# A change to a kernel

A Trainium2 kernel in raw Bass. Each change is traced through the code before it is run; then its result is given, and at the end why.

## The inputs

From the reference program:

~~~python
kernel_name = 'mk_metaformer_d1_conv_nhwc128_r4_91893a'
_drawn_inputs = setup_inputs
def setup_inputs(seed: int=0):
    np.random.seed(seed)
    _w = jnp.asarray
    def _rec_inputs():
        import jax
        import jax.numpy as jnp
        _gk = jax.random.key(seed)
        x = -7.109e-05 + 0.9999 * jax.random.normal(jax.random.fold_in(_gk, 1), (32, 32, 32, 32), jnp.float32)
        return x
    x = _rec_inputs()
    def _L0_conv_setup():
        import jax, jax.numpy as jnp
        import numpy as np
        B, H, W, C = (32, 32, 32, 32)
        key = jax.random.key(seed)
        k1, k2 = jax.random.split(key)
        x = jax.random.normal(k1, (B, H, W, C), dtype=jnp.float32)
        W_sel = jax.random.normal(k2, (C, 4), dtype=jnp.float32) * 0.05
        b_sel = jnp.zeros((4,), dtype=jnp.float32)
        return {'x': x, 'W_sel': W_sel, 'b_sel': b_sel}
    _L0_conv_all = _L0_conv_setup()
    _L0_conv_in = {k: v for k, v in _L0_conv_all.items() if k in ('W_sel', 'b_sel')}
    del _L0_conv_all
    def _L0_ffn_setup():
        import jax, jax.numpy as jnp
        import numpy as np
        B, S, D, E, H, O, K = (128, 512, 32, 16, 128, 32, 8)
        key = jax.random.key(seed)
        k0, k1, k2, k3 = jax.random.split(key, 4)
        x = jax.random.normal(k0, (B, S, D), dtype=jnp.float32)
        gate_w = jax.random.normal(k1, (E, D), dtype=jnp.float32) * (1.0 / np.sqrt(D))
        gate_b = jnp.zeros((E,), dtype=jnp.float32)
        weight1 = jax.random.uniform(k2, (E, D + 1, H), dtype=jnp.float32, minval=-1.0, maxval=1.0) * (1.0 / np.sqrt(D + 1))
        weight2 = jax.random.uniform(k3, (E, H + 1, O), dtype=jnp.float32, minval=-1.0, maxval=1.0) * (1.0 / np.sqrt(H + 1))
        return {'x': x, 'gate_w': gate_w, 'gate_b': gate_b, 'weight1': weight1, 'weight2': weight2}
    _L0_ffn_all = _L0_ffn_setup()
    _L0_ffn_in = {k: v for k, v in _L0_ffn_all.items() if k in ('gate_w', 'gate_b', 'weight1', 'weight2')}
    del _L0_ffn_all
    return {'x': x, 'L0_conv_W_sel': _L0_conv_in['W_sel'], 'L0_conv_b_sel': _L0_conv_in['b_sel'], 'L0_ffn_gate_w': _L0_ffn_in['gate_w'], 'L0_ffn_gate_b': _L0_ffn_in['gate_b'], 'L0_ffn_weight1': _L0_ffn_in['weight1'], 'L0_ffn_weight2': _L0_ffn_in['weight2']}
def setup_inputs(seed=0):
    import zlib
    import numpy as np
    out = dict(_drawn_inputs(seed))
    spreads = {'L0_conv_b_sel': (0.0, 0.1), 'L0_ffn_gate_b': (0.0, 0.1)}
    factors = {'L0_conv_W_sel': 8.0, 'L0_ffn_gate_w': 8.0, 'L0_ffn_weight1': 8.0, 'L0_ffn_weight2': 8.0}
    for name, (base, spread) in spreads.items():
        noise = np.random.default_rng([zlib.crc32(name.encode()), seed]).standard_normal(out[name].shape)
        drawn = base * np.exp(spread * noise) if base else spread * noise
        out[name] = jnp.asarray(drawn.astype(out[name].dtype))
    for name, factor in factors.items():
        out[name] = (out[name] * factor).astype(out[name].dtype)
    return out
~~~

## The kernel

This version passes the check below. Parts that the changes do not touch are left out, as marked.

~~~python
from contextlib import ExitStack
import concourse.bass as bass
from concourse import mybir
ALU = mybir.AluOpType
ACT = mybir.ActivationFunctionType
AX = mybir.AxisListType
F32 = mybir.dt.float32
P = 128
BANK = 512
TOPK = 8
ROTS = 4
EPS_IN = 1e-6
EPS_TOK = 1e-5
class Links:
    def __init__(self, eng, sem, per):
        self.eng, self.sem, self.per = eng, sem, per
    def begin(self, n):
        self.base, self.i = n * self.per, 0
    def then(self, ins):
        self.i += 1
        ins.then_inc(self.sem, 1)
        self.eng.wait_ge(self.sem, self.base + self.i)
    def end(self):
        assert self.i == self.per, (self.i, self.per)
def reach(eng, sem, value):
    if value > 0:
        eng.wait_ge(sem, value)
# ... lines 28 to 37 left out
):
    B, HH, WW, C = x.shape
    E, _, H = weight1.shape
    O = weight2.shape[2]
    S = HH * WW
    Q = HH // 2
    T = 2
    K = Q // T
    HB = B // 2
    GB = 4
    NG = B // GB
    HG = HB // GB
    NP = NG // 2
    PB = 2 * GB
    NC = 4
    CK = K // NC
    NCH = 2 * NC
# ... lines 55 to 61 stand in the diff
        def sem(name):
            return ctx.enter_context(nc.semaphore(name))
# ... lines 64 to 70 stand in the diff
        centre = sb("centre", [P, P])
        own_slot = sb("own_slot", [P, PB, O])
        tile_of = sb("tile_of", [P, T, Q])
# ... lines 74 to 76 left out
        eps_in = sb("eps_in", [P, 1])
# ... lines 78 to 90 left out
        w1_raw = sb("w1_raw", [P, E // RB, H])
        w1 = sb("w1", [P, E // RB, H])
        b1 = sb("b1", [E, H])
# ... lines 94 to 100 stand in the diff
        sum1 = sb("sum1", [P, K, B])
        mean = sb("mean", [P, K, B])
        mean_sq = sb("mean_sq", [P, K, B])
        ssum1 = sb("ssum1", [P, K, B])
        var1 = sb("var1", [P, K, B])
        ln1 = sb("ln1", [P, K, B])
        r1 = sb("r1", [P, K, B])
        h1 = sb("h1", [P, K, B])
        n1 = sb("n1", [P, 2, K, B])
        rstd1 = sb("rstd1", [P, K, B])
# ... lines 111 to 115 left out
        r2 = sb("r2", [P, K, B])
        h2 = sb("h2", [P, K, B])
        n2 = sb("n2", [P, 2, K, B])
        rstd2 = sb("rstd2", [P, K, B])
# ... lines 120 to 136 left out
        slots = sb("slots", [P, NP, RB, C])
        slots_c = sb("slots_c", [P, E, B])
        hidden = sb("hidden", [H, E, B])
# ... lines 140 to 145 stand in the diff
        masks = sem("masks_made")
        fills = sem("fills_made")
        setup_link = sem("setup_link")
# ... lines 149 to 155 left out
        sum1_ready = sem("sum1_ready")
# ... lines 157 to 160 left out
        ssum1_ready = sem("ssum1_ready")
        var1_ready = sem("var1_ready")
# ... lines 163 to 169 stand in the diff
        rot_link = sem("rot_link")
        rot_shifted = sem("rot_shifted")
# ... lines 172 to 176 left out
        x1_ready = sem("x1_ready")
        square2_ready = sem("square2_ready")
        ssum2_ready = sem("ssum2_ready")
        stat2_link = sem("stat2_link")
        var2_ready = sem("var2_ready")
# ... lines 182 to 188 stand in the diff
        max_link = sem("max_link")
        neg_max_ready = sem("neg_max_ready")
# ... lines 191 to 194 left out
        picked_ready = sem("picked_ready")
# ... lines 196 to 205 left out
        spread_ready = sem("spread_ready")
        scattered = sem("scattered")
        added = sem("added")
        stored = sem("stored")
# ... lines 210 to 250 stand in the diff
            def constants():
                sp.dma_start(wsel[:], W_sel.unsqueeze(0).broadcast_to([GB, C, ROTS])).then_inc(c_loaded, 16)
                sp.dma_start(bsel[:], b_sel.rearrange("(a k) -> a k", a=1).broadcast_to([P, ROTS])
# ... lines 254 to 256 left out
                sp.dma_start(b2_rows[:], weight2[:, H, :]).then_inc(c_loaded, 16)
# ... lines 258 to 260 left out
            def expert_weights():
                by_row = weight1[:, 0:C, :].rearrange("(k r) c h -> r c k h", r=RB)
                for r in range(RB):
# ... lines 264 to 282 stand in the diff
            link.begin(0)
            link.then(pool.memset(ident[:], 0.0))
            link.then(pool.memset(same_image[:], 1.0))
# ... lines 286 to 293 left out
            link.then(pool.affine_select(out=own_slot[:], in_=own_slot[:], compare_op=ALU.is_ge, fill=0.0,
                                         base=0, pattern=[[-E, PB], [0, O]], channel_multiplier=1))
            link.end()
# ... lines 297 to 326 stand in the diff
                stat2_l.begin(g)
                stat2_l.then(pool.tensor_scalar(group(msq2, g), group(ssum2, g), 1.0 / C, 0.0,
                                                ALU.mult, ALU.add))
                stat2_l.then(pool.tensor_tensor(group(vraw2, g), group(msq2, g), group(mean_sq, g),
                                                ALU.subtract))
# ... lines 332 to 365 stand in the diff
            def square_input(c):
# ... lines 367 to 382 stand in the diff
                act.activation(psum[:, ROT + h, EXP_AT:EXP_AT + n],
                               psum[:, ROT + h, SHIFT_AT:SHIFT_AT + n], ACT.Exp).then_inc(rot_exp_ready, 1)
# ... lines 385 to 391 stand in the diff
                act.wait_ge(ln2_link, 2 * g + 1)
                act.activation(group(r2, g), group(ln2, g), ACT.Exp, scale=-0.5).then_inc(ln2_link, 1)
                act.wait_ge(ln2_link, 2 * g + 2)
                act.activation(group(h2, g), group(r2, g), ACT.Square, scale=0.5 ** 0.5).then_inc(r2_ready, 1)
            def keep_t(g):
                for half in range(2):
                    act.wait_ge(turned, turn_no("t", g, half) + 1)
                    reach(act, logits_done, 2 * (g - 2) + half + 1)
                    act.activation(t_chan[:, g % 2, half * BANK:half * BANK + BANK],
                                   psum[:, TURN + half], ACT.Copy).then_inc(turn_kept, 1)
            def keep_take(q):
                reach(act, gathered, q - 1)
                for half in range(2):
                    act.wait_ge(turned, turn_no("take", q, half) + 1)
                    act.activation(take_tok[:, q % 2, half * 4:half * 4 + 4].rearrange("p k r -> p (k r)"),
                                   psum[:, TURN + half], ACT.Copy).then_inc(turn_kept, 1)
            def exp_rows(q):
                act.wait_ge(neg_max_ready, q + 1)
                rows_q = psum[:, ROWS:ROWS + 2].rearrange("p s k -> p (s k)")
                act.activation(rows_q, rows_q, ACT.Exp, bias=neg_max[:, q:q + 1],
                               accum_out=den[:, q:q + 1]).then_inc(prob_ready, 1)
                act.activation(top_e[:, q], top[:, q], ACT.Exp, bias=neg_max[:, q:q + 1]
                               ).then_inc(prob_ready, 1)
            def keep_w1():
                act.wait_ge(w1_centred, 1)
                act.activation(w1[:].rearrange("p k h -> p (k h)"), psum[:, ROT], ACT.Copy
                               ).then_inc(w1_ready, 1)
            def hidden_units(w):
                lo, hi = WAVES[w]
                n = (hi - lo) * PB
                act.wait_ge(hidden_done, w + 1)
                act.activation(hidden[:, :, lo * PB:hi * PB],
# ... lines 424 to 486 stand in the diff
            gate_l = Links(dve, gate_link, 3)
            rot_l = Links(dve, rot_link, 2)
            weight_l = Links(dve, weight_link, 2)
            max_l = Links(dve, max_link, 2)
            def make_tables():
# ... lines 492 to 508 left out
                for q in range(ROTS):
                    at = slice(n * q, n * q + n)
                    dve.tensor_copy(bsel_turn[at], bsel_win[at, 3 - q:7 - q]).then_inc(tables, 1)
# ... lines 512 to 517 left out
            def gate_rows_ready():
# ... lines 519 to 527 left out
            def keep_gate():
                dve.wait_ge(gate_turned, 1)
# ... lines 530 to 540 stand in the diff
                dve.tensor_tensor(
                    wsel_rhs[:, h].rearrange("p j b k -> p j (b k)"),
                    psum[:, ROT + h, POOLED_AT:POOLED_AT + HG].unsqueeze(2).broadcast_to([P, HG, GB * WIN]),
                    wsel_own[:].rearrange("p b k -> p (b k)").unsqueeze(1).broadcast_to([P, HG, GB * WIN]),
                    ALU.mult).then_inc(wsel_rhs_ready, 1)
# ... lines 546 to 568 left out
            def mix_turns(g):
# ... lines 570 to 572 left out
                at = WEIGHT_AT + n * j
                dve.tensor_tensor(
# ... lines 575 to 577 left out
                    same_tile[:].rearrange("p q t h -> p q (t h)").unsqueeze(1)
                    .broadcast_to([P, GB, ROTS, m]), ALU.mult).then_inc(mix_ready, 1)
            def add_turns(g):
# ... lines 581 to 589 stand in the diff
            def max_rows(q):
                dve.wait_ge(logits_done, 4 * q + 4)
                max_l.begin(q)
                max_l.then(dve.max(top[:, q], psum[:, ROWS:ROWS + 2].rearrange("p s k -> p (s k)")))
                max_l.then(dve.tensor_tensor(gb_max[:, q:q + 1], top[:, q, 0:1], gateb[:], ALU.add))
                max_l.end()
                dve.tensor_tensor(neg_max[:, q:q + 1], gateb[:], gb_max[:, q:q + 1], ALU.subtract
                                  ).then_inc(neg_max_ready, 1)
            def pick_rows(q):
# ... lines 599 to 604 left out
                dve.tensor_tensor(picked[:, q], prob, rest[:], ALU.subtract).then_inc(picked_ready, 1)
# ... lines 606 to 608 left out
            def keep_slots(q):
# ... lines 610 to 614 left out
                dve.scalar_tensor_tensor(
                    slots[:, q], psum[:, GATH, C:2 * C].unsqueeze(1).broadcast_to([P, RB, C]),
                    par_rden[:, q, 1:2], slot_half[:, q].unsqueeze(1).broadcast_to([P, RB, C]),
                    ALU.mult, ALU.add).then_inc(slots_ready, 1)
            def keep_turned_slots(q):
                dve.wait_ge(slots_turned, q + 1)
                dve.tensor_tensor(slots_c[:, :, q * PB:q * PB + PB].rearrange("p (k r) b -> p k r b", r=RB),
                                  psum[:, ROT, 0:P].rearrange("p (b k r) -> p k r b", r=RB, b=PB),
                                  same_image[:].rearrange("p (r c) -> p c r", c=C)[:, 0].unsqueeze(1)
                                  .unsqueeze(3).broadcast_to([P, E // RB, RB, PB]), ALU.mult
                                  ).then_inc(slots_c_ready, 1)
            def bias_out(w):
                lo, hi = WAVES[w]
                n = (hi - lo) * PB
                dve.wait_ge(slot_out_done, w + 1)
                dve.tensor_tensor(slot_out[:, lo * PB:hi * PB],
                                  psum[0:O, OUTS[w], 0:E * n].rearrange("p (e b) -> p b e", b=n),
                                  b2[:].unsqueeze(1).broadcast_to([O, n, E]), ALU.add
                                  ).then_inc(slot_out_ready, 1)
            def spread_out(w):
                lo, hi = WAVES[w]
                dve.wait_ge(slot_out_turned, w + 1)
                for q in range(lo, hi):
                    dve.scalar_tensor_tensor(
                        spread[:, q], psum[:, BACK[w], q * O:q * O + O].unsqueeze(1).broadcast_to([P, PB, O]),
                        rden[:, q:q + 1], own_slot[:], ALU.mult, ALU.mult).then_inc(spread_ready, 1)
            def add_slots(lo, hi):
# ... lines 642 to 724 stand in the diff
                pe.wait_ge(masks, 1)
                pe.wait_ge(gate_diag_ready, 1)
                pe.transpose(psum[:, CONV, 0:GB * E], gate_diag[:].rearrange("p b c -> p (b c)"),
                             ident[0:GB * E, 0:GB * E])
                pe.transpose(psum[0:O, CONV + 1, 0:E], b2_rows[:], ident[0:E, 0:E]
# ... lines 730 to 736 stand in the diff
                    for s in range(CK):
                        mm = pe.matmul(psum[:, ROT + h, POOLED_AT + j:POOLED_AT + j + 1],
                                       group(ys, h * HG + j)[:, CK * i + s].rearrange("p b c -> p (b c)"), ones[:, 0:1],
                                       start=(i + j + s == 0), stop=(i == NC - 1 and s == CK - 1),
                                       skip_group_check=True)
                mm.then_inc(pooled, 1)
            def rot_select(h):
# ... lines 744 to 746 left out
                for q in range(ROTS):
                    mm = pe.matmul(psum[n * q:n * q + n, ROT + h, LOGIT_AT:LOGIT_AT + HB * ROTS], ones[:],
                                   v[:, :, 3 - q:7 - q], start=True, stop=True)
                mm.then_inc(rot_logits, 1)
            def turn_images(g):
                pe.wait_ge(mix_ready, g + 1)
                pe.wait_ge(gate_ready, 2)
                for half in range(2):
                    reach(pe, x1_ready, 2 * (g - 1) + half + 1)
                    for i in range(2):
                        b = GB * g + 2 * half + i
                        mm = pe.matmul(psum[:, CONV + half, i * K * C:(i + 1) * K * C], mix[:, b],
# ... lines 759 to 765 stand in the diff
                        mm = pe.transpose(psum[:, TURN + half, i * P:i * P + P],
                                          group(ys, g)[:, 4 * half + i].rearrange("p b c -> p (b c)"), ident[:])
                    mm.then_inc(turned, 1)
            def gate_logits(g):
                reach(pe, picked_ready, g // 2)
                m = GB * E
                for half in range(2):
                    pe.wait_ge(turn_kept, turn_no("t", g, half) + 1)
                    pe.matmul(psum[m * (g % 2):m * (g % 2) + m, ROWS + half], gate_cols[:],
                              t_chan[:, g % 2, half * BANK:half * BANK + BANK], start=True, stop=True
                              ).then_inc(logits_done, 1)
            def turn_take(q):
                pe.wait_ge(picked_ready, q + 1)
                for half in range(2):
                    reach(pe, turn_kept, turn_no("take", q, half) - 1)
                    for i in range(4):
                        s = 4 * half + i
                        mm = pe.transpose(psum[:, TURN + half, i * P:i * P + P],
                                          picked[:, q, s * P:s * P + P], ident[:])
                    mm.then_inc(turned, 1)
            def gather(q):
                pe.wait_ge(turn_kept, turn_no("take", q, 1) + 1)
                pe.wait_ge(mix_ready, NG)
                reach(pe, slots_ready, q)
                m = P // ROTS
                for s in range(K):
                    for j in range(ROTS):
                        b = q * PB + 2 * j
                        mm = pe.matmul(psum[m * j:m * j + m, GATH, 0:2 * C], take_tok[:, q % 2, s, m * j:m * j + m],
                                       ys[:, s, b:b + 2], start=(s == 0), stop=(s == K - 1),
                                       skip_group_check=True)
                mm.then_inc(gathered, 1)
            def centre_w1():
                pe.wait_ge(w_loaded, 16 * (RB + 2))
                pe.wait_ge(tables, 3 * ROTS + 1)
                pe.wait_ge(mix_ready, HG)
                pe.matmul(psum[:, ROT], centre[:], w1_raw[:].rearrange("p k h -> p (k h)"), start=True,
                          stop=True).then_inc(w1_centred, 1)
            def turn_slots(q):
# ... lines 805 to 811 stand in the diff
            def hidden_units(w):
                lo, hi = WAVES[w]
# ... lines 814 to 819 left out
                for k in range(E // RB):
                    mm = pe.matmul(psum[:, HID[w], k * RB * n:(k + 1) * RB * n], w1[:, k],
                                   slots_c[:, k * RB:(k + 1) * RB, lo * PB:hi * PB],
                                   start=False, stop=(k == E // RB - 1), skip_group_check=True)
                mm.then_inc(hidden_done, 1)
            def slot_outputs(w):
# ... lines 826 to 828 left out
                pe.wait_ge(x1_ready, 2 * NG)
                for e in range(E):
                    mm = pe.matmul(psum[0:O, OUTS[w], e * n:e * n + n], w2[:, e], hidden[:, e, lo * PB:hi * PB],
                                   start=True, stop=True)
                mm.then_inc(slot_out_done, 1)
            def turn_outputs(w):
                lo, hi = WAVES[w]
                pe.wait_ge(slot_out_ready, w + 1)
                if w == 1:
                    pe.wait_ge(slots_ready, NP)
                for q in range(lo, hi):
                    mm = pe.transpose(psum[:, BACK[w], q * O:q * O + O],
                                      slot_out[:, q * PB:q * PB + PB].rearrange("p b e -> p (b e)"),
                                      ident[0:O, 0:O])
                mm.then_inc(slot_out_turned, 1)
# ... lines 844 to 915 stand in the diff
    import numpy as _np
    import concourse.bacc as _bacc
# ... lines 918 to 931 left out
~~~

## The check

Each version is built for the chip and then run in the instruction-level simulator with its race detector on. The run must end, and the outputs must be finite and agree with the reference within bounds. A version can fail by a data race, a semaphore race, a deadlock, NaN or inf, wrong values, a read of memory that it has not written, or a refusal by the build. The simulator fills memory that was never written with NaN and refuses most reads of bytes that still belong to an earlier tile. The race detector takes semaphore waits and drains, with what follows from them, as order. Queue order serves between TensorE's matmuls and transposes, except in the row-tile case below; on another engine it does not order a compute instruction's write after an earlier compute instruction's read, whatever the distance. It also counts as data races, when nothing orders them, two engines on one PSUM bank and 32-partition quadrant, reads included; two matmuls from different row tiles of one tiling mode into one bank and quadrant; and two Pool instructions in which different Q7 cores both read or both write the same 16 partitions, the cores being counted from each operand's start partition. A wait on an engine's compute instruction covers its earlier compute instructions. Most reads of SBUF or PSUM bytes last written under another tensor's name are refused, padding included.

## Change 1, to the kernel above

~~~diff
--- before.py
+++ after.py
@@ -55,7 +55,7 @@
     RB = P // C
     WIN = 2 * ROTS - 1
     assert (HH, WW, C, E, H, O, K) == (32, 32, 32, 16, 128, 32, 8) and PB * E == P
-    WAVES = [(0, 3), (3, 4)]
+    WAVES = [(0, 2), (2, 4)]
     with ExitStack() as ctx:
         def sb(name, shape):
             return ctx.enter_context(nc.sbuf_tensor(name, shape, F32))
@@ -64,7 +64,6 @@
         psum = ctx.enter_context(nc.psum_tensor("psum", [P, 8, BANK], F32))
         CONV, TURN, ROWS, ROT, GATH = 0, 2, 4, 6, 7
         HID, OUTS, BACK = (ROT, TURN), (CONV, TURN + 1), (CONV + 1, GATH)
-        SUM_BANKS = (ROWS, ROWS + 1, CONV, CONV + 1)
         POOLED_AT, LOGIT_AT, SHIFT_AT, EXP_AT, WEIGHT_AT = 0, 64, 128, 192, 256
         ident = sb("ident", [P, P])
         same_image = sb("same_image", [P, P])
@@ -94,7 +93,7 @@
         w2 = sb("w2", [H, E, O])
         b2_rows = sb("b2_rows", [E, O])
         b2 = sb("b2", [O, E])
-        xs = sb("xs", [P, K, B, C])
+        xs = sb("xs", [P, B, K, C])
         ys = sb("ys", [P, K, B, C])
         square1 = sb("square1", [P, 2, CK, HB, C])
         square2 = sb("square2", [P, 2, K, GB, C])
@@ -140,6 +139,7 @@
         slot_out = sb("slot_out", [O, B, E])
         spread = sb("spread", [P, NP, PB, O])
         x_loaded = [sem(f"x_chunk_{c}_loaded") for c in range(NCH)]
+        first_loaded = [sem(f"first_quadrant_{i}_loaded") for i in range(4)]
         c_loaded = sem("constants_loaded")
         w_loaded = sem("expert_weights_loaded")
         mask_link = sem("mask_link")
@@ -163,7 +163,9 @@
         ln1_link = sem("ln1_link")
         r1_ready = sem("r1_ready")
         norm1_link = sem("norm1_link")
-        y_ready = sem("y_ready")
+        rstd1_ready = sem("rstd1_ready")
+        y_by_pool = sem("y_by_pool")
+        y_by_dve = sem("y_by_dve")
         pooled = sem("pooled")
         wsel_rhs_ready = sem("wsel_rhs_ready")
         rot_logits = sem("rot_logits")
@@ -182,7 +184,9 @@
         ln2_link = sem("ln2_link")
         r2_ready = sem("r2_ready")
         norm2_link = sem("norm2_link")
-        t_ready = sem("t_ready")
+        rstd2_ready = sem("rstd2_ready")
+        t_by_pool = sem("t_by_pool")
+        t_by_dve = sem("t_by_dve")
         turned = sem("turned")
         turn_kept = sem("turn_kept")
         logits_done = sem("logits_done")
@@ -210,41 +214,69 @@
         block = ctx.enter_context(nc.Block())
         def quadrant(a, q, t, s, b):
             at = K * t + s
-            if q == 0:
-                v = a[b, 0:Q, at]
-            elif q == 1:
+            if q == 1:
                 v = a[b, at, Q:WW]
             elif q == 2:
                 v = a[b, Q:HH, WW - 1 - at]
             else:
                 v = a[b, HH - 1 - at, 0:Q]
             return v.rearrange("b h c -> h b c")
+        def first_quadrant(a, t, s, b):
+            at = K * t + s
+            return a[b, 0:Q, at:at + K // 2].rearrange("b h s c -> h b (s c)")
         def rows(q, t):
             return slice(2 * Q * q + Q * t, 2 * Q * q + Q * t + Q)
+        def first_rows(t, s, b):
+            return xs[rows(0, t), b, s:s + K // 2].rearrange("p b s c -> p b (s c)")
         def moves(i):
-            return [(q, t, CK * i + s) for s in range(CK) for q in range(ROTS) for t in range(T)]
-        N_MOVES = ROTS * T * CK
-        def load(eng, c, part, of):
+            return [(q, t, CK * i + s) for s in range(CK) for q in range(1, ROTS) for t in range(T)]
+        N_MOVES = (ROTS - 1) * T * CK
+        def load(eng, c, part):
             h, i = divmod(c, NC)
             b = slice(HB * h, HB * h + HB)
-            for q, t, s in moves(i)[part::of]:
-                eng.dma_start(xs[rows(q, t), s, b], quadrant(x, q, t, s, b)).then_inc(x_loaded[c], 16)
-        def store(eng, b, i, part, of):
-            for q, t, s in moves(i)[part::of]:
-                eng.dma_start(quadrant(out, q, t, s, b), xs[rows(q, t), s, b]).then_inc(stored, 16)
+            for q, t, s in moves(i)[part]:
+                eng.dma_start(xs[rows(q, t), b, s], quadrant(x, q, t, s, b)).then_inc(x_loaded[c], 16)
+        def load_first(eng, h, s, t):
+            b = slice(HB * h, HB * h + HB)
+            eng.dma_start(first_rows(t, s, b), first_quadrant(x, t, s, b)
+                          ).then_inc(first_loaded[2 * h + s // (K // 2)], 16)
+        def store(eng, h, i, part):
+            b = slice(HB * h, HB * h + HB)
+            for q, t, s in moves(i)[part]:
+                eng.dma_start(quadrant(out, q, t, s, b), xs[rows(q, t), b, s]).then_inc(stored, 16)
+        def store_first(eng, h, s, t):
+            b = slice(HB * h, HB * h + HB)
+            eng.dma_start(first_quadrant(out, t, s, b), first_rows(t, s, b)).then_inc(stored, 16)
+        EVERY, EVEN, ODD = slice(None), slice(0, None, 2), slice(1, None, 2)
+        N_STORES = 2 * (NC * N_MOVES + 2 * T)
         def chunk(v, c):
             h, i = divmod(c, NC)
             return v[:, CK * i:CK * i + CK, HB * h:HB * h + HB]
+        def chunk_pair(v, j):
+            h, i = divmod(j, 2)
+            return v[:, 2 * CK * i:2 * CK * i + 2 * CK, HB * h:HB * h + HB]
         def group(v, g):
             return v[:, :, GB * g:GB * g + GB]
+        xs_slots = xs[:].rearrange("p b s c -> p s b c")
         LAST = NP - 1
-        FIRST = slice(0, LAST * PB)
-        FINAL = slice(LAST * PB, B)
         TURNS = [("t", 0), ("t", 1), ("t", 2), ("t", 3), ("take", 0), ("t", 4), ("t", 5), ("take", 1),
-                 ("t", 6), ("t", 7), ("take", 2), ("take", 3)]
+                 ("t", 6), ("take", 2), ("t", 7), ("take", 3)]
         def turn_no(kind, n, half):
             return 2 * TURNS.index((kind, n)) + half
-        SUMS = [(q, i) for i in range(NC) for q in range(LAST)] + [(LAST, i) for i in range(NC)]
+        SUMS = [(q, i) for w in range(2) for i in range(NC) for q in range(*WAVES[w])]
+        N_FIRST = len(SUMS) // 2
+        def sum_bank(n):
+            return CONV + n % 2 if n < N_FIRST else (ROWS, ROWS + 1, CONV, CONV + 1)[n % 4]
+        def bank_free(n):
+            return max([m + 1 for m in range(n) if sum_bank(m) == sum_bank(n)], default=0)
+        DVE_Y = (1, 3, 7)
+        DVE_T = (0, 1)
+        def wait_y(eng, c):
+            mine = [k for k in range(c + 1) if (k in DVE_Y) == (c in DVE_Y)]
+            eng.wait_ge(y_by_dve if c in DVE_Y else y_by_pool, len(mine))
+        def wait_t(eng, g):
+            mine = [k for k in range(g + 1) if (k in DVE_T) == (g in DVE_T)]
+            eng.wait_ge(t_by_dve if g in DVE_T else t_by_pool, len(mine))
         N_CONST = 16 * 5
         @block.sync
         def _(sp):
@@ -264,19 +296,29 @@
                     sp.dma_start(w1_raw[C * r:C * r + C], by_row[r]).then_inc(w_loaded, 16)
                 sp.dma_start(b1[:], weight1[:, C, :]).then_inc(w_loaded, 16)
                 sp.dma_start(w2[:], weight2[:, 0:H, :].rearrange("e h o -> h e o")).then_inc(w_loaded, 16)
-            for c in range(2):
-                load(sp, c, 0, 1)
+            for s in (0, K // 2):
+                load_first(sp, 0, s, 0)
+                for c in range(NC // 2):
+                    load(sp, (c if s == 0 else c + NC // 2), EVEN)
             constants()
-            for c in range(2, NCH):
-                load(sp, c, 0, 1)
+            for s in (0, K // 2):
+                for t in range(T):
+                    load_first(sp, 1, s, t)
+                for c in range(NC // 2):
+                    load(sp, NC + (c if s == 0 else c + NC // 2), slice(0, 8))
             expert_weights()
             for i in range(NC):
-                sp.wait_ge(added, LAST * (i + 1))
-                store(sp, FIRST, i, 0, 2)
+                sp.wait_ge(added, 2 * (i + 1))
+                store(sp, 0, i, EVERY)
+                if i % 2:
+                    for t in range(T):
+                        store_first(sp, 0, CK * (i - 1), t)
             for i in range(NC):
-                sp.wait_ge(added, LAST * NC + i + 1)
-                store(sp, FINAL, i, 0, 2)
-            sp.wait_ge(stored, 16 * 2 * NC * N_MOVES)
+                sp.wait_ge(added, N_FIRST + 2 * (i + 1))
+                store(sp, 1, i, EVEN)
+                if i % 2:
+                    store_first(sp, 1, CK * (i - 1), 0)
+            sp.wait_ge(stored, 16 * N_STORES)
         @block.gpsimd
         def _(pool):
             link = Links(pool, mask_link, 7)
@@ -297,30 +339,33 @@
             pool.affine_select(out=own_slot[:], in_=own_slot[:], compare_op=ALU.is_ge, fill=0.0,
                                base=E - 1, pattern=[[E, PB], [0, O]], channel_multiplier=-1
                                ).then_inc(masks, 1)
-            norm1_l = Links(pool, norm1_link, 3)
+            norm1_l = Links(pool, norm1_link, 2)
             stat2_l = Links(pool, stat2_link, 2)
-            norm2_l = Links(pool, norm2_link, 3)
+            norm2_l = Links(pool, norm2_link, 2)
             def centre_input(c):
                 pool.wait_ge(sum1_ready, c + 1)
                 m = chunk(mean, c)
                 pool.tensor_scalar(m, chunk(sum1, c), 1.0 / C, 0.0, ALU.mult, ALU.add).then_inc(mean_ready, 1)
                 pool.wait_ge(mean_ready, c + 1)
-                pool.tensor_tensor(chunk(ys, c), chunk(xs, c),
+                pool.tensor_tensor(chunk(ys, c), chunk(xs_slots, c),
                                    m.unsqueeze(3).broadcast_to([P, CK, HB, C]), ALU.subtract
                                    ).then_inc(centred, 1)
                 pool.tensor_tensor(chunk(mean_sq, c), m, m, ALU.mult).then_inc(mean_sq_ready, 1)
+            def rstd_input(j):
+                pool.wait_ge(var1_ready, j + 1)
+                pool.wait_ge(r1_ready, j + 1)
+                a, b = chunk_pair(n1[:, 0], j), chunk_pair(n1[:, 1], j)
+                norm1_l.begin(j)
+                norm1_l.then(pool.tensor_tensor(a, chunk_pair(h1, j), chunk_pair(var1, j), ALU.mult))
+                norm1_l.then(pool.tensor_scalar(b, a, -1.0, 1.5, ALU.mult, ALU.add))
+                norm1_l.end()
+                pool.tensor_tensor(chunk_pair(rstd1, j), b, chunk_pair(r1, j), ALU.mult
+                                   ).then_inc(rstd1_ready, 1)
             def norm_input(c):
-                pool.wait_ge(var1_ready, c + 1)
-                pool.wait_ge(r1_ready, c + 1)
-                a, b, r = chunk(n1[:, 0], c), chunk(n1[:, 1], c), chunk(rstd1, c)
-                norm1_l.begin(c)
-                norm1_l.then(pool.tensor_tensor(a, chunk(h1, c), chunk(var1, c), ALU.mult))
-                norm1_l.then(pool.tensor_scalar(b, a, -1.0, 1.5, ALU.mult, ALU.add))
-                norm1_l.then(pool.tensor_tensor(r, b, chunk(r1, c), ALU.mult))
-                norm1_l.end()
+                pool.wait_ge(rstd1_ready, c // 2 + 1)
                 pool.tensor_tensor(chunk(ys, c), chunk(ys, c),
-                                   r.unsqueeze(3).broadcast_to([P, CK, HB, C]), ALU.mult
-                                   ).then_inc(y_ready, 1)
+                                   chunk(rstd1, c).unsqueeze(3).broadcast_to([P, CK, HB, C]), ALU.mult
+                                   ).then_inc(y_by_pool, 1)
             def var_tokens(g):
                 pool.wait_ge(ssum2_ready, g + 1)
                 pool.wait_ge(mean_sq_ready, NC * (g // HG + 1))
@@ -332,34 +377,49 @@
                 stat2_l.end()
                 pool.tensor_scalar(group(var2, g), group(vraw2, g), 0.0, EPS_TOK, ALU.max, ALU.add
                                    ).then_inc(var2_ready, 1)
-            def norm_tokens(g):
+            def rstd_tokens(g):
                 pool.wait_ge(r2_ready, g + 1)
-                a, b, r = group(n2[:, 0], g), group(n2[:, 1], g), group(rstd2, g)
+                a, b = group(n2[:, 0], g), group(n2[:, 1], g)
                 norm2_l.begin(g)
                 norm2_l.then(pool.tensor_tensor(a, group(h2, g), group(var2, g), ALU.mult))
                 norm2_l.then(pool.tensor_scalar(b, a, -1.0, 1.5, ALU.mult, ALU.add))
-                norm2_l.then(pool.tensor_tensor(r, b, group(r2, g), ALU.mult))
                 norm2_l.end()
-                pool.tensor_tensor(group(ys, g), group(xs, g),
-                                   r.unsqueeze(3).broadcast_to([P, K, GB, C]), ALU.mult
-                                   ).then_inc(t_ready, 1)
+                pool.tensor_tensor(group(rstd2, g), b, group(r2, g), ALU.mult).then_inc(rstd2_ready, 1)
+            def norm_tokens(g):
+                pool.wait_ge(rstd2_ready, g + 1)
+                pool.tensor_tensor(group(ys, g), group(xs_slots, g),
+                                   group(rstd2, g).unsqueeze(3).broadcast_to([P, K, GB, C]), ALU.mult
+                                   ).then_inc(t_by_pool, 1)
             centre_input(0)
             centre_input(1)
+            centre_input(2)
+            rstd_input(0)
             norm_input(0)
-            centre_input(2)
-            norm_input(1)
             centre_input(3)
+            rstd_input(1)
             norm_input(2)
-            norm_input(3)
-            for c in range(4, NCH):
-                centre_input(c)
-                if c > 4:
-                    norm_input(c - 1)
+            centre_input(4)
+            centre_input(5)
+            rstd_input(2)
+            norm_input(4)
+            norm_input(5)
+            centre_input(6)
+            centre_input(7)
             var_tokens(0)
-            norm_input(NCH - 1)
-            norm_tokens(0)
-            for g in range(1, NG):
+            rstd_input(3)
+            rstd_tokens(0)
+            norm_input(6)
+            var_tokens(1)
+            rstd_tokens(1)
+            var_tokens(2)
+            rstd_tokens(2)
+            var_tokens(3)
+            norm_tokens(2)
+            rstd_tokens(3)
+            norm_tokens(3)
+            for g in range(4, NG):
                 var_tokens(g)
+                rstd_tokens(g)
                 norm_tokens(g)
         @block.scalar
         def _(act):
@@ -367,16 +427,17 @@
                 act.wait_ge(centred, c + 1)
                 reach(act, ssum1_ready, c - 1)
                 act.activation(square1[:, c % 2], chunk(ys, c), ACT.Square).then_inc(square1_ready, 1)
-            def rsqrt_input(c):
-                act.wait_ge(ssum1_ready, c + 1)
-                act.activation(chunk(ln1, c), chunk(ssum1, c), ACT.Ln, bias=eps_in[:, 0:1], scale=1.0 / C
-                               ).then_inc(ln1_link, 1)
-                act.activation(chunk(var1, c), chunk(ssum1, c), ACT.Identity, bias=eps_in[:, 0:1],
+            def rsqrt_input(j):
+                act.wait_ge(ssum1_ready, 2 * j + 2)
+                act.activation(chunk_pair(ln1, j), chunk_pair(ssum1, j), ACT.Ln, bias=eps_in[:, 0:1],
+                               scale=1.0 / C).then_inc(ln1_link, 1)
+                act.activation(chunk_pair(var1, j), chunk_pair(ssum1, j), ACT.Identity, bias=eps_in[:, 0:1],
                                scale=1.0 / C).then_inc(var1_ready, 1)
-                act.wait_ge(ln1_link, 2 * c + 1)
-                act.activation(chunk(r1, c), chunk(ln1, c), ACT.Exp, scale=-0.5).then_inc(ln1_link, 1)
-                act.wait_ge(ln1_link, 2 * c + 2)
-                act.activation(chunk(h1, c), chunk(r1, c), ACT.Square, scale=0.5 ** 0.5).then_inc(r1_ready, 1)
+                act.wait_ge(ln1_link, 2 * j + 1)
+                act.activation(chunk_pair(r1, j), chunk_pair(ln1, j), ACT.Exp, scale=-0.5).then_inc(ln1_link, 1)
+                act.wait_ge(ln1_link, 2 * j + 2)
+                act.activation(chunk_pair(h1, j), chunk_pair(r1, j), ACT.Square, scale=0.5 ** 0.5
+                               ).then_inc(r1_ready, 1)
             def exp_rot(h):
                 act.wait_ge(rot_shifted, h + 1)
                 n = HB * ROTS
@@ -385,7 +446,7 @@
             def square_tokens(g):
                 act.wait_ge(x1_ready, 2 * g + 2)
                 reach(act, ssum2_ready, g - 1)
-                act.activation(square2[:, g % 2], group(xs, g), ACT.Square).then_inc(square2_ready, 1)
+                act.activation(square2[:, g % 2], group(xs_slots, g), ACT.Square).then_inc(square2_ready, 1)
             def rsqrt_tokens(g):
                 act.wait_ge(var2_ready, g + 1)
                 act.activation(group(ln2, g), group(var2, g), ACT.Ln).then_inc(ln2_link, 1)
@@ -424,63 +485,69 @@
                                psum[:, HID[w], 0:E * n].rearrange("p (e b) -> p e b", b=n), ACT.Gelu
                                ).then_inc(hidden_ready, 1)
             act.preload_act_table_set("natural_log_exp_and_others")
+            for s in (0, K // 2):
+                load_first(act, 0, s, 1)
+                for c in range(NC // 2):
+                    load(act, (c if s == 0 else c + NC // 2), ODD)
             act.wait_ge(fills, 2)
             square_input(0)
+            square_input(1)
             rsqrt_input(0)
-            square_input(1)
+            square_input(2)
+            load(act, 4, slice(8, None))
+            square_input(3)
             rsqrt_input(1)
-            square_input(2)
+            load(act, 5, slice(8, None))
+            square_input(4)
+            load(act, 6, slice(8, None))
+            square_input(5)
             rsqrt_input(2)
-            square_input(3)
+            load(act, 7, slice(8, None))
+            exp_rot(0)
+            square_input(6)
+            square_input(7)
+            square_tokens(0)
             rsqrt_input(3)
-            square_input(4)
-            rsqrt_input(4)
-            exp_rot(0)
-            for c in range(5, NCH):
-                square_input(c)
-                rsqrt_input(c)
-            square_tokens(0)
+            square_tokens(1)
             rsqrt_tokens(0)
-            square_tokens(1)
-            keep_w1()
+            square_tokens(2)
             rsqrt_tokens(1)
-            square_tokens(2)
-            exp_rot(1)
             keep_t(0)
             rsqrt_tokens(2)
             square_tokens(3)
             keep_t(1)
+            exp_rot(1)
             rsqrt_tokens(3)
-            square_tokens(4)
             keep_t(2)
             exp_rows(0)
+            keep_t(3)
+            square_tokens(4)
+            keep_take(0)
             rsqrt_tokens(4)
             square_tokens(5)
-            keep_t(3)
             rsqrt_tokens(5)
+            exp_rows(1)
+            keep_w1()
+            keep_t(4)
             square_tokens(6)
-            keep_take(0)
-            keep_t(4)
+            keep_t(5)
+            keep_take(1)
+            square_tokens(7)
             rsqrt_tokens(6)
-            square_tokens(7)
-            exp_rows(1)
-            keep_t(5)
+            exp_rows(2)
+            keep_t(6)
             rsqrt_tokens(7)
-            keep_take(1)
-            keep_t(6)
-            exp_rows(2)
+            hidden_units(0)
+            keep_take(2)
             keep_t(7)
-            keep_take(2)
             exp_rows(3)
-            hidden_units(0)
             keep_take(3)
             hidden_units(1)
             for i in range(NC):
-                act.wait_ge(added, LAST * (i + 1))
-                store(act, FIRST, i, 1, 2)
-            for i in range(NC):
-                act.wait_ge(added, LAST * NC + i + 1)
-                store(act, FINAL, i, 1, 2)
+                act.wait_ge(added, N_FIRST + 2 * (i + 1))
+                store(act, 1, i, ODD)
+                if i % 2:
+                    store_first(act, 1, CK * (i - 1), 1)
         @block.vector
         def _(dve):
             setup_l = Links(dve, setup_link, 7)
@@ -530,11 +597,22 @@
                 dve.tensor_copy(gate_cols[:], psum[:, CONV, 0:GB * E]).then_inc(gate_ready, 1)
                 dve.tensor_copy(b2[:], psum[0:O, CONV + 1, 0:E]).then_inc(gate_ready, 1)
             def sum_input(c):
+                dve.wait_ge(first_loaded[c // 2], 16 * T)
                 dve.wait_ge(x_loaded[c], 16 * N_MOVES)
-                dve.tensor_reduce(chunk(sum1, c), chunk(xs, c), AX.X, ALU.add).then_inc(sum1_ready, 1)
+                dve.tensor_reduce(chunk(sum1, c), chunk(xs_slots, c), AX.X, ALU.add).then_inc(sum1_ready, 1)
             def ssum_input(c):
                 dve.wait_ge(square1_ready, c + 1)
                 dve.tensor_reduce(chunk(ssum1, c), square1[:, c % 2], AX.X, ALU.add).then_inc(ssum1_ready, 1)
+            def norm_input(c):
+                dve.wait_ge(rstd1_ready, c // 2 + 1)
+                dve.tensor_tensor(chunk(ys, c), chunk(ys, c),
+                                  chunk(rstd1, c).unsqueeze(3).broadcast_to([P, CK, HB, C]), ALU.mult
+                                  ).then_inc(y_by_dve, 1)
+            def norm_tokens(g):
+                dve.wait_ge(rstd2_ready, g + 1)
+                dve.tensor_tensor(group(ys, g), group(xs_slots, g),
+                                  group(rstd2, g).unsqueeze(3).broadcast_to([P, K, GB, C]), ALU.mult
+                                  ).then_inc(t_by_dve, 1)
             def select_turns(h):
                 dve.wait_ge(pooled, NC * h + NC)
                 dve.wait_ge(tables, 3 * ROTS + 1)
@@ -581,9 +659,8 @@
                 for half in range(2):
                     dve.wait_ge(conv_done, 2 * g + half + 1)
                     b = GB * g + 2 * half
-                    v = xs[:, :, b:b + 2].rearrange("p k b c -> p b k c")
-                    dve.tensor_tensor(v, psum[:, CONV + half].rearrange("p (b k c) -> p b k c", b=2, c=C), v,
-                                      ALU.add).then_inc(x1_ready, 1)
+                    v = xs[:, b:b + 2].rearrange("p b k c -> p (b k c)")
+                    dve.tensor_tensor(v, psum[:, CONV + half], v, ALU.add).then_inc(x1_ready, 1)
             def ssum_tokens(g):
                 dve.wait_ge(square2_ready, g + 1)
                 dve.tensor_reduce(group(ssum2, g), square2[:, g % 2], AX.X, ALU.add).then_inc(ssum2_ready, 1)
@@ -642,83 +719,91 @@
                 for n in range(lo, hi):
                     q, i = SUMS[n]
                     dve.wait_ge(scattered, n + 1)
-                    v = xs[:, CK * i:CK * i + CK, q * PB:q * PB + PB]
+                    v = xs_slots[:, CK * i:CK * i + CK, q * PB:q * PB + PB]
                     dve.tensor_tensor(
-                        v, psum[:, SUM_BANKS[n % 4]].rearrange("p (s b c) -> p s b c", s=CK, c=O), v, ALU.add
+                        v, psum[:, sum_bank(n)].rearrange("p (s b c) -> p s b c", s=CK, c=O), v, ALU.add
                         ).then_inc(added, 1)
             dve.memset(eps_in[:], EPS_IN).then_inc(fills, 1)
             dve.memset(ones[:], 1.0).then_inc(fills, 1)
             sum_input(0)
             sum_input(1)
+            sum_input(2)
             ssum_input(0)
-            sum_input(2)
             ssum_input(1)
-            make_tables()
-            gate_rows_ready()
             sum_input(3)
             ssum_input(2)
+            make_tables()
+            norm_input(1)
+            ssum_input(3)
+            gate_rows_ready()
+            sum_input(4)
+            norm_input(3)
             keep_gate()
-            sum_input(4)
-            ssum_input(3)
+            ssum_input(4)
             sum_input(5)
-            ssum_input(4)
-            sum_input(6)
             select_turns(0)
-            sum_input(7)
             rot_shift(0)
             ssum_input(5)
             rot_weights(0)
             mix_turns(0)
-            ssum_input(6)
+            sum_input(6)
             mix_turns(1)
             mix_turns(2)
-            ssum_input(7)
             add_turns(0)
             mix_turns(3)
+            ssum_input(6)
+            sum_input(7)
             add_turns(1)
             ssum_tokens(0)
+            ssum_input(7)
             add_turns(2)
             ssum_tokens(1)
+            ssum_tokens(2)
+            norm_tokens(0)
+            norm_input(7)
+            add_turns(3)
+            norm_tokens(1)
             select_turns(1)
-            add_turns(3)
+            ssum_tokens(3)
             rot_shift(1)
-            ssum_tokens(2)
             rot_weights(1)
-            for g in range(4, NG):
-                mix_turns(g)
+            mix_turns(4)
+            max_rows(0)
             add_turns(4)
-            ssum_tokens(3)
+            mix_turns(5)
+            pick_rows(0)
+            ssum_tokens(4)
             add_turns(5)
-            ssum_tokens(4)
-            max_rows(0)
-            add_turns(6)
-            pick_rows(0)
+            mix_turns(6)
+            mix_turns(7)
             ssum_tokens(5)
             max_rows(1)
+            add_turns(6)
+            keep_slots(0)
+            pick_rows(1)
+            keep_turned_slots(0)
             add_turns(7)
             ssum_tokens(6)
-            pick_rows(1)
-            keep_slots(0)
             ssum_tokens(7)
             max_rows(2)
-            keep_turned_slots(0)
-            pick_rows(2)
             keep_slots(1)
             keep_turned_slots(1)
+            pick_rows(2)
+            bias_out(0)
+            spread_out(0)
+            add_slots(0, 2)
             max_rows(3)
-            pick_rows(3)
+            add_slots(2, 4)
             keep_slots(2)
             keep_turned_slots(2)
-            bias_out(0)
-            spread_out(0)
+            pick_rows(3)
+            add_slots(4, 7)
             keep_slots(3)
-            add_slots(0, 3)
             keep_turned_slots(3)
-            add_slots(3, 9)
+            add_slots(7, 8)
             bias_out(1)
-            add_slots(9, 12)
             spread_out(1)
-            add_slots(12, 16)
+            add_slots(8, 16)
         @block.tensor
         def _(pe):
             def gate_turn():
@@ -730,7 +815,7 @@
                              ).then_inc(gate_turned, 1)
             def pool_chunk(c):
                 h, i = divmod(c, NC)
-                pe.wait_ge(y_ready, c + 1)
+                wait_y(pe, c)
                 if c == 0:
                     pe.wait_ge(fills, 2)
                 for j in range(HG):
@@ -759,7 +844,7 @@
                                        ys[:, :, b], start=True, stop=True)
                     mm.then_inc(conv_done, 1)
             def turn_t(g):
-                pe.wait_ge(t_ready, g + 1)
+                wait_t(pe, g)
                 for half in range(2):
                     reach(pe, turn_kept, turn_no("t", g, half) - 1)
                     for i in range(4):
@@ -805,7 +890,7 @@
                 pe.wait_ge(slots_ready, q + 1)
                 pe.wait_ge(w1_ready, 1)
                 reach(pe, slots_c_ready, q)
-                if q == LAST:
+                if q == 2:
                     pe.wait_ge(hidden_ready, 1)
                 pe.matmul(psum[:, ROT, 0:P], slots[:, q].rearrange("p r c -> p (r c)"), ident[:], start=True,
                           stop=True).then_inc(slots_turned, 1)
@@ -844,72 +929,74 @@
             def scatter(lo, hi):
                 for n in range(lo, hi):
                     q, i = SUMS[n]
-                    pe.wait_ge(spread_ready, LAST if q < LAST else NP)
-                    pe.wait_ge(picked_ready, NP)
-                    reach(pe, added, n - 3)
+                    pe.wait_ge(spread_ready, 2 if n < N_FIRST else NP)
+                    pe.wait_ge(picked_ready, 2 if n < N_FIRST else NP)
+                    reach(pe, added, bank_free(n))
                     for a in range(CK):
                         s = CK * i + a
-                        mm = pe.matmul(psum[:, SUM_BANKS[n % 4], a * PB * O:(a + 1) * PB * O],
+                        mm = pe.matmul(psum[:, sum_bank(n), a * PB * O:(a + 1) * PB * O],
                                        picked[:, q, s * P:s * P + P], spread[:, q].rearrange("p b o -> p (b o)"),
                                        start=True, stop=True)
                     mm.then_inc(scattered, 1)
+            pool_chunk(0)
+            pool_chunk(1)
             gate_turn()
-            for c in range(NC):
-                pool_chunk(c)
+            pool_chunk(2)
+            pool_chunk(3)
             rot_select(0)
+            pool_chunk(4)
             turn_images(0)
-            pool_chunk(4)
+            pool_chunk(5)
             turn_images(1)
-            centre_w1()
             turn_images(2)
-            pool_chunk(5)
+            turn_images(3)
+            turn_t(0)
             pool_chunk(6)
+            gate_logits(0)
+            turn_t(1)
             pool_chunk(7)
             rot_select(1)
-            turn_images(3)
-            turn_t(0)
-            turn_images(4)
-            gate_logits(0)
-            turn_t(1)
-            turn_images(5)
             gate_logits(1)
             turn_t(2)
+            turn_images(4)
+            turn_t(3)
+            turn_images(5)
+            centre_w1()
+            turn_take(0)
+            gate_logits(2)
             turn_images(6)
-            turn_t(3)
-            gate_logits(2)
             gate_logits(3)
-            turn_take(0)
-            turn_images(7)
             turn_t(4)
             gather(0)
+            turn_images(7)
+            turn_slots(0)
             turn_t(5)
+            turn_take(1)
             gate_logits(4)
-            turn_slots(0)
             gate_logits(5)
-            turn_take(1)
+            gather(1)
+            turn_slots(1)
             turn_t(6)
-            gather(1)
+            hidden_units(0)
+            turn_take(2)
+            slot_outputs(0)
             turn_t(7)
+            turn_outputs(0)
             gate_logits(6)
-            turn_slots(1)
+            scatter(0, 2)
             gate_logits(7)
-            turn_take(2)
             gather(2)
             turn_slots(2)
+            scatter(2, 4)
             turn_take(3)
-            hidden_units(0)
+            scatter(4, 6)
             gather(3)
-            slot_outputs(0)
-            turn_outputs(0)
-            scatter(0, 3)
             turn_slots(3)
-            scatter(3, 6)
+            scatter(6, 8)
             hidden_units(1)
-            scatter(6, 9)
             slot_outputs(1)
-            scatter(9, 10)
             turn_outputs(1)
-            scatter(10, 16)
+            scatter(8, 16)
 _INS = ["x", "L0_conv_W_sel", "L0_conv_b_sel", "L0_ffn_gate_w", "L0_ffn_gate_b", "L0_ffn_weight1", "L0_ffn_weight2"]
 _OUTS = [((32, 32, 32, 32), "float32")]
 def kernel(**inputs):
~~~

### Trace

1. The hunks in order.
   - `WAVES` becomes (0,2),(2,4), and `SUM_BANKS` goes.
   - `xs` becomes [P, B, K, C], the same bytes as before.
   - New semaphores are `first_loaded[4]`, `rstd1_ready`, `y_by_pool`/`y_by_dve`, `rstd2_ready` and `t_by_pool`/`t_by_dve`.
   - Loads and stores: quadrant 0 moves in half-K pieces, the rest is split over SP and ACT except half 0's stores, which are all on SP, `N_MOVES` is redone and `N_STORES` is new.
   - `TURNS`, `SUMS`, `sum_bank`, `bank_free`, `wait_y` and `wait_t` are new or redone.
   - Pool: the rstd work is split from the normalising and, for the input, is done per chunk pair. `norm1_l` and `norm2_l` drop to 2 links.
   - ACT: `rsqrt_input` works on pairs, there are loads and stores, and the order is new.
   - DVE: `norm_input(1,3,7)` and `norm_tokens(0,1)` are added, `add_turns` takes a flat view, and the order is new.
   - PE: the waits use `wait_y`/`wait_t`, `turn_slots(2)` waits `hidden_ready`, `scatter` has new waits, and the order is new.

2. Do the load counts agree? K=8, so CK=2 and `N_MOVES` = 3·2·2 = 12. Half 0 has 6 EVEN moves on SP and 6 ODD on ACT. Half 1 has `slice(0, 8)` = 8 on SP and 4 on ACT. Both give 12, so 192. `first_loaded[2 * h + s // 4]` gets two DMAs, and `sum_input` waits `16 * T` = 32, the full sum. `first_loaded[c // 2]` is s 0..3 for c=0,1 and s 4..7 for c=2,3. `at:at + 4` with c gives 128 contiguous floats on both sides. The Trainium skill says of DMA semaphores that only the full count means landed data, and these are full counts.

3. Do the stores agree? Half 0 has 4·12 + 4 = 52. Half 1 has 24+2 on each of SP and ACT, again 52. `N_STORES` = 2·(48+4) = 104, which matches. `SUMS` starts (0,0),(1,0),(0,1),(1,1), so `added` ≥ 2(i+1) covers chunk i of images 0..15. `store_first(..., CK * (i - 1), t)` takes slots 0..3 at i=1 and 4..7 at i=3, all added by then.

4. Is any `ys` overwrite unordered? DVE `norm_input(1)` waits `rstd1_ready` 1. That follows `r1_ready` 1, then ACT's `ssum1_ready` ≥ 2, then the squares of chunks 0 and 1 that read `ys`. Closed. `norm_tokens(g)` follows `rstd2_ready`, then r2, var2, ssum2, square2, `x1_ready` 2g+2 and `conv_done`, which comes after PE's conv reads of that group and the pool chunks before it. Closed. `wait_y(7)` asks `y_by_dve` 3 (1,3,7). `wait_y(6)` asks `y_by_pool` 5 (0,2,4,5,6). `wait_t(7)` asks `t_by_pool` 6 (2..7). Each producer runs in that order.

5. Do the links close? `norm1_l.begin(j)` with 2 links and j=0..3 in order ends at base 2j+2. `ln1_link` rises 2 per pair. `square1[:, c % 2]` is reused after `ssum1_ready` c-1. `chunk_pair(v, 3)` is h=1, slots 4..7, the same as chunks 6 and 7.

6. Layout of `add_turns`: `psum[:, CONV + half]` holds (i, k, c) = 2·8·32 = 512 and `v` is b,k,c flat. They match. In `add_slots`, `xs_slots` is p s b c, matching `"p (s b c) -> p s b c"`.

7. PSUM banks. The first eight scatters use banks 0 and 1. Bank 0 was read by `bias_out(0)`, which precedes `slot_out_ready` 1 in `turn_outputs(0)`. Bank 1 was read by `spread_out(0)`, and scatter waits `spread_ready` 2. n=8,9 use banks 4 and 5 after `picked_ready` 4. n=10 waits `added` 7, and n=11 waits 8. `turn_slots(2)` reuses bank 6 after `hidden_ready` 1. No conflict here.

8. Turn order. PE runs t0 t1 t2 t3 take0 t4 t5 take1 t6 take2 t7 take3. ACT's keeps run in the same order, and both equal `TURNS`. Closed.

9. Do the queues progress early on? Chunk 7's last four moves are issued by ACT after `rsqrt_input(2)`, which needs `ssum_input(5)`. DVE runs that before `sum_input(7)`. `exp_rot(0)` follows `rsqrt_input(2)`, and DVE has `ssum_input(5)` between `rot_shift(0)` and `rot_weights(0)`. `select_turns(1)` needs `pool_chunk(7)`, which needs `norm_input(7)`, issued earlier on DVE. `max_rows(0)` needs `gate_logits(1)`, ahead of the `turn_images(4)` that needs `mix_turns(4)`. `keep_slots(0)` needs `gather(0)`, which needs `mix_ready` 8, and `mix_turns(7)` is earlier. `keep_turned_slots(0)` needs `w1_ready`, given by `keep_w1` after `exp_rows(1)`, which needs only `max_rows(1)`. All advance.

10. Middle part. `max_rows(2)` needs `gate_logits(5)`. `pick_rows(2)` needs `exp_rows(2)`. `turn_take(2)` then passes. `slot_outputs(0)` needs `x1_ready` 16, from `add_turns(7)`, which is earlier. `bias_out(0)`, `spread_out(0)` and `scatter(0, 2)` follow, so DVE completes `add_slots(0, 2)`. `gate_logits(7)` needs `keep_t(7)`, whose `logits_done` 12 is met, so `max_rows(3)` completes.

11. What comes next on each queue? DVE has `add_slots(2, 4)`, then `keep_slots(2)`. PE has `gather(2)`, `turn_slots(2)`, then `scatter(2, 4)`. `add_slots` at n=2 does `dve.wait_ge(scattered, n + 1)`, so it needs 3. `scattered` is at 2 after `scatter(0, 2)`, and its next increment is in `scatter(2, 4)`.

12. Can PE reach that scatter? `turn_slots(2)` holds `pe.wait_ge(slots_ready, q + 1)`, that is 3. `slots_ready` is raised once by each `keep_slots`, through `.then_inc(slots_ready, 1)`. `keep_slots(0)` and `(1)` give 2. The third is `keep_slots(2)`, which DVE issues after `add_slots(2, 4)`. DVE therefore waits on PE's `scatter(2, 4)`, while PE, in front of it, waits on DVE's `keep_slots(2)`. The cycle is closed.

13. Could something else free it? The only other use of `slots_ready` seen is waits, and `scattered` is raised only in `scatter`. Neither ACT nor Pool raises either one. The three later interleavings would be fine in themselves: `scatter(4, 6)` precedes the wait of `turn_slots(3)`, but `add_slots(4, 7)` needs `scattered` 7, raised by `scatter(6, 8)`. That scatter stands after `turn_slots(3)`, which waits `slots_ready` 4 from `keep_slots(3)`, issued after `add_slots(4, 7)`. So this step's opening is wrong for that pair: the same cycle appears there again.

14. Weighing. Loads, layouts, PSUM reuse and the split normalising close on the lines quoted. The crossed order of `add_slots(2, 4)` / `keep_slots(2)` against `turn_slots(2)` / `scatter(2, 4)` does not depend on timing. Forecast: the run stops with DVE waiting for `scattered` 3 and PE for `slots_ready` 3, before the second pair of sums.

Verdict before the run: it deadlocks (chance of passing: 3 in 100).

### Result

The version deadlocked.

~~~text
DeadlockException: Deadlock detected!
simulate(): machine quiescent with 11 timeline(s) still parked — deadlock:
  Core 0: PE waits for DVE, DVE waits for PE.
  Core 0: PE is stuck at I-1477 (EventSemaphore, just before kernel.py:895): slots_ready (Sem171) is 2 and must be >= 3. DVE I-970 (TensorScalarPtr, kernel.py:692) would add 1, but comes 4 instructions after I-963, where DVE is stuck; 1 more instruction would add to it.
  Core 0: DVE is stuck at I-963 (TensorTensor, kernel.py:723): scattered (Sem180) is 2 and must be >= 3. PE I-1484 (Matmult, kernel.py:937) would add 1, but comes 5 instructions after I-1477, where PE is stuck; 13 more instructions would add to it.
  Core 0: ACT is stuck at I-670 (Activation, kernel.py:467): turned (Sem159) is 22 and must be >= 23. PE I-1495 (Matmult, kernel.py:868) would add 1, but comes 13 instructions after I-1477, where PE is stuck; 1 more instruction would add to it.
  Core 0: PL is stuck at I-1641 (EventSemaphore, just after kernel.py:390): barrie
~~~

## Trying a fix

Steps 12 and 13 found it: PE parked in `turn_slots(2)` at `slots_ready` 2 of 3, DVE in `add_slots(2, 4)` at `scattered` 2 of 3. A repair must issue `scatter(2, 4)` before `turn_slots(2)`, and likewise `scatter(6, 8)` before `turn_slots(3)`.

~~~diff
--- before.py
+++ after.py
@@ -987,11 +987,11 @@
             gate_logits(7)
             gather(2)
+            scatter(2, 4)
             turn_slots(2)
-            scatter(2, 4)
             turn_take(3)
             scatter(4, 6)
             gather(3)
+            scatter(6, 8)
             turn_slots(3)
-            scatter(6, 8)
             hidden_units(1)
             slot_outputs(1)
~~~

The moved scatters need only `added` 1 and 2, then 5 and 6, all raised by sums DVE issues before the matching `keep_slots`. `gather(2)` and `gather(3)` stay ahead, so `keep_slots` can follow, then `turn_slots`. Banks 0 and 1 stay guarded by `bank_free`. The tail never ran: a race in the second wave or the stores could still appear, and waits in the left-out lines cannot be checked. A pass is much likelier. Chance of passing: 87 in 100.

The patched version passed the check.

The run confirms that both swaps together let the version finish and pass; neither was run alone, and the patched version was not run on a chip. It cures the crossing without a new wait. "Need only" is not exact: the moved scatters also wait for `spread_ready` 2 and `picked_ready` 2, which `scatter(0, 2)` has already passed. "A repair must issue" is too strong: on DVE, `keep_slots(2)` could instead precede `add_slots(2, 4)`, and `keep_slots(3)` precede `add_slots(4, 7)`.

## Why change 1 failed

The rule comes from the code and the message: a stop is certain when, on each of two in-order queues, the increment sits behind the wait that the other queue's increment would release, and nothing else can meet either wait. The Trainium skill's page on debugging hangs lists unsatisfiable waits as a cause, so a chip would hang too. Before the change every `keep_slots` stood ahead of `add_slots(0, 3)`, so nothing crossed.

The trace in hindsight. Step 12 decided it. Step 13 is false where it says "The three later interleavings would be fine in themselves"; the same step corrects this and reaches the second cycle. The failing run stops before that point, so it does not show the second cycle; the patched version removes it by issuing `scatter(6, 8)` before `turn_slots(3)`. The recounts of loads, stores, `bank_free` and turns in steps 2, 3, 7 and 8 hold.

To carry over. When the interleaving of two engines' call lists is rearranged, walk both lists together with the semaphore counts, and check for every wait that it can be met by what the other engine issues before a wait of its own that only this engine's work after that wait can meet.
